# A change to a kernel

A Trainium2 kernel in raw Bass. Each change is traced through the code before it is run; then its result is given, and at the end why.

## The inputs

From the reference program:

~~~python
kernel_name = 'mk_conv_seq_d2_conv_nhwc512_17ea09'
~~~

The reference program's inputs, by name, type and shape:

~~~text
x: float32 [8, 32, 32, 512]
L0_conv_gn_scale: float32 [512]
L0_conv_gn_bias: float32 [512]
L0_conv_w_qkv: float32 [512, 1536]
L0_conv_b_qkv: float32 [1536]
L0_conv_w_out: float32 [512, 512]
L0_conv_b_out: float32 [512]
L1_conv_ln_g: float32 [512]
L1_conv_ln_b: float32 [512]
L1_conv_wq: float32 [512, 512]
L1_conv_bq: float32 [512]
L1_conv_wv: float32 [512, 512]
L1_conv_bv: float32 [512]
L1_conv_dw_w: float32 [512, 1, 7, 7]
L1_conv_dw_b: float32 [512]
L1_conv_pw_w: float32 [2, 512, 1, 1]
L1_conv_mq_w: float32 [512, 512]
L1_conv_mq_b: float32 [512]
L1_conv_mk_w: float32 [512, 512]
L1_conv_mk_b: float32 [512]
L1_conv_mv_w: float32 [512, 512]
L1_conv_mv_b: float32 [512]
L1_conv_mo_w: float32 [512, 512]
L1_conv_mo_b: float32 [512]
L1_conv_mlp_w: float32 [512, 512]
L1_conv_mlp_b: float32 [512]
~~~

## The kernel

This version passes the check below. Parts that the changes do not touch are left out, as marked.

~~~python
from contextlib import ExitStack
import concourse.bass as bass
from concourse import mybir
F32 = mybir.dt.float32
F32R = mybir.dt.float32r
ACT = mybir.ActivationFunctionType
ALU = mybir.AluOpType
AX = mybir.AxisListType.X
P = 128
B = 8
TOK = 1024
C = 512
CT = C // P
TT = TOK // P
NH = 8
HD = C // NH
HALF = TOK // 2
HW = 32
GRID = 16
NS = GRID * GRID
KS = 7
PADW = HW + KS - 1
SB_START = 16512
SB_END = 229344
class Region:
    def __init__(self, nc, start, end):
        self.nc, self.at, self.end = nc, start, end
    def take(self, name, shape, dt=F32):
        size = 4
        for n in shape[1:]:
            size *= n
        size = (size + 31) // 32 * 32
        assert self.at + size <= self.end, (name, self.at + size - self.end)
        t = self.nc.alloc_sbuf_tensor_at(name, shape, dt, offset=self.at)
        self.at += size
        return t
def raw(ap):
    return ap.bitcast(F32)
def own_half(h):
    return slice(HD * (h % 2), HD * (h % 2) + HD)
def other_half(h):
    return slice(HD * (1 - h % 2), HD * (1 - h % 2) + HD)
def v_hi(tile):
    return tile.rearrange("p (q f d) -> p q f d", q=NH // 2, f=4)[:, :, 0:4:3, :]
def v_lo(tile):
    return tile.rearrange("p (q f d) -> p q f d", q=NH // 2, f=4)[:, :, 1:3, :]
def by_head(ap):
    return ap.rearrange("p (q e d) -> p q e d", q=NH // 2, e=2)
def make_identity(pool, ident, done):
    pool.memset(ident[:], 0.0).then_inc(done, 1)
    pool.wait_ge(done, 1)
    pool.affine_select(out=ident[:], in_=ident[:], compare_op=ALU.not_equal, fill=1.0, base=0,
                       pattern=[[-1, P]], channel_multiplier=1).then_inc(done, 1)
def layer0(nc, x, gn_scale, gn_bias, w_qkv, b_qkv, w_out, b_out, x2, n_images=B):
    NB = TOK // 256
    U = NH * TT
    QSCALE = 1.0 / HD
    with ExitStack() as ctx:
        def sem(name):
            return ctx.enter_context(nc.semaphore("a_" + name))
        ps = ctx.enter_context(nc.psum_tensor("a_ps", [P, 8, 512], F32))
        R = Region(nc, SB_START, SB_END)
# ... lines 63 to 83 left out
        qs = R.take("a_qs", [P, 2, TOK], F32R)
# ... lines 85 to 91 left out
        S = Region(nc, split, SB_END)
        xh = S.take("a_xh", [P, CT, TOK], F32R)
        xl = S.take("a_xl", [P, CT, TOK], F32R)
        S = Region(nc, v_at, v_at + 32768)
# ... lines 96 to 100 left out
        W = Region(nc, v_at, v_at + 32768)
        wq_raw = W.take("a_wq_raw", [P, CT, 3 * C])
        wo_raw = W.take("a_wo_raw", [P, CT, C])
        W = Region(nc, work, split)
# ... lines 105 to 118 left out
        staged, score, max_ok, exp_ok = sem("staged"), sem("score"), sem("max_ok"), sem("exp_ok")
        tr_ps, ph_ok, pl_ok, inv_ok = sem("tr_ps"), sem("ph_ok"), sem("pl_ok"), sem("inv_ok")
# ... lines 121 to 132 left out
        STAGE = 5
        AVERAGE_AT = 2
        POWER_AT = 3
        mv = small[:, 8:16].rearrange("p (c m) -> p c m", m=2)
        def turn_tile(pe, t):
            for c in range(CT):
                mm = pe.transpose(ps[:, t % 4, c * P:(c + 1) * P], xtok[:, t, c * P:(c + 1) * P], ident[:])
            return mm
        def keep_tile(act, t):
            return act.activation(xt[:, :, t * P:(t + 1) * P], ps[:, t % 4, :].rearrange("p (c n) -> p c n", c=CT),
                                  ACT.Copy)
        def average(pe):
            return pe.matmul(ps[:, 0, 0:8], group[:], small[:, 0:8], start=True, stop=True)
        def stats(dve, s):
            for c in range(CT):
                dve.bn_stats(bn[:, c, s, :], xt[:, c, s * HALF:(s + 1) * HALF]).then_inc(bn_ok, 1)
        def moments(dve, link):
            dve.wait_ge(bn_ok, 2 * CT)
            for c in range(CT):
                dve.bn_aggr(mv[:, c, :], bn[:, c, :, :].rearrange("p s k -> p (s k)")).then_inc(bn_ag, 1)
            dve.wait_ge(bn_ag, CT)
            link(dve.tensor_tensor(small[:, 16:20], mv[:, :, 0], mv[:, :, 0], ALU.mult))
            dve.tensor_copy(small[:, 0:4], mv[:, :, 0]).then_inc(st_ok, 1)
            dve.tensor_tensor(small[:, 4:8], small[:, 16:20], mv[:, :, 1], ALU.add).then_inc(st_ok, 1)
        def variance(dve, link):
            dve.wait_ge(st_ps, 1)
            link(dve.tensor_copy(small[:, 20:28], ps[:, 0, 0:8]))
            link(dve.tensor_tensor(small[:, 28:32], small[:, 20:24], small[:, 20:24], ALU.mult))
            link(dve.tensor_tensor(small[:, 28:32], small[:, 24:28], small[:, 28:32], ALU.subtract))
            dve.tensor_scalar(small[:, 28:32], small[:, 28:32], 0.0, 1e-6, ALU.max, ALU.add).then_inc(var_ok, 1)
        def affine(dve, link):
            dve.wait_ge(rstd_ok, 1)
            link(dve.tensor_tensor(small[:, 32:36], small[:, 32:36], vec[:, 0:4], ALU.mult))
            link(dve.tensor_tensor(small[:, 36:40], small[:, 20:24], small[:, 32:36], ALU.mult))
            link(dve.tensor_tensor(small[:, 36:40], vec[:, 4:8], small[:, 36:40], ALU.subtract))
        def normalise(dve, c):
            return dve.tensor_scalar(xt[:, c, :], xt[:, c, :], small[:, 32 + c:33 + c], small[:, 36 + c:37 + c],
                                     ALU.mult, ALU.add)
        def high(act, c):
            return act.activation(xh[:, c, :], xt[:, c, :], ACT.Copy)
        def low(dve, c):
            return dve.tensor_tensor(xl[:, c, :], xt[:, c, :], raw(xh[:, c, :]), ALU.subtract)
        def project(pe, g):
            kind, m, s = groups[g]
            for k in range(CT):
                if kind == "qk":
                    w, n = slice(m * P, (m + 1) * P), slice(s * HALF, (s + 1) * HALF)
                    pairs = ((wqh[:, k, w], xh[:, k, n]), (wqh[:, k, w], xl[:, k, n]), (wql[:, k, w], xh[:, k, n]))
                else:
                    w, n = slice(2 * C, 3 * C), slice(m * P, (m + 1) * P)
                    pairs = ((xh[:, k, n], wqh[:, k, w]), (xh[:, k, n], wql[:, k, w]), (xl[:, k, n], wqh[:, k, w]))
                for e, (a, b) in enumerate(pairs):
                    mm = pe.matmul(ps[:, g % 8, :], a, b, start=k == 0 and e == 0, stop=k == CT - 1 and e == 2)
            return mm
        EARLY = 2
        with nc.Block() as block:
            @block.sync
            def _(sp):
                for t in range(TT):
                    sp.dma_start(xtok[:, t, :], x[0, t * P:(t + 1) * P, :]).then_inc(x_ld[t], 16)
                sp.dma_start(rows[0:4, :], gn_scale.rearrange("(t p) -> t p", p=P)).then_inc(ld, 16)
                sp.dma_start(rows[4:8, :], gn_bias.rearrange("(t p) -> t p", p=P)).then_inc(ld, 16)
                sp.dma_start(rows[8:20, :], b_qkv.rearrange("(t p) -> t p", p=P)).then_inc(ld, 16)
                for k in range(CT):
                    sp.dma_start(wq_raw[:, k, :], w_qkv[k * P:(k + 1) * P, :]).then_inc(wq_ld[k], 16)
                sp.dma_start(wo_raw[:], w_out.rearrange("(t p) n -> p t n", p=P)).then_inc(wo_ld, 16)
                sp.dma_start(bo_raw[:], b_out.partition_broadcast(P)).then_inc(wo_ld, 16)
# ... lines 200 to 215 left out
            def _(act):
                for t in range(TT):
                    act.wait_ge(xt_ps, t + 1)
                    keep_tile(act, t).then_inc(xt_sb, 1)
                for k in range(CT):
                    act.wait_ge(wq_ld[k], 16)
                    act.activation(wqh[:, k, :], wq_raw[:, k, :], ACT.Copy).then_inc(spl, 1)
                    act.wait_ge(xn_ok, k + 1)
                    high(act, k).then_inc(xh_ok, 1)
                act.wait_ge(wo_ld, 32)
                act.activation(woh[:], wo_raw[:], ACT.Copy).then_inc(spl, 1)
# ... lines 227 to 252 left out
                def link(ins):
                    steps[0] += 1
                    ins.then_inc(chain, 1)
                    dve.wait_ge(chain, steps[0])
# ... lines 257 to 280 left out
        def image(i, after=None):
            with nc.Block() as block:
                @block.sync
                def _(sp):
                    for h in range(NH):
                        p, j = h // 2, h % 2
                        sp.wait_ge(qk_sb, 4 if p == 0 else 4 + 4 * p)
                        if h >= 2:
                            sp.wait_ge(score, TT * (h - 1))
                        for half in range(2):
                            rows_ = slice(HD * half, HD * half + HD)
                            sp.dma_start(raw(qs[rows_, j, :]), qk[own_half(h), p, :]).then_inc(s_ld[j], 16)
                            sp.dma_start(raw(kl[rows_, j, :]), qk[own_half(h), CT + p, :]).then_inc(s_ld[j], 16)
                    if after is not None:
                        for j in range(2):
                            sp.wait_ge(s_ld[j], 64 * (NH // 2))
                        for t in range(TT):
                            sp.dma_start(xtok[:, t, :], after[i, t * P:(t + 1) * P, :]).then_inc(x_ld[t], 16)
                    sp.wait_ge(tr_ps, 2 * U)
                    for t in range(TT):
                        sp.dma_start(tok[:, t, :], x[i, t * P:(t + 1) * P, :]).then_inc(r_ld[t], 16)
# ... lines 302 to 306 left out
                def _(pe):
# ... lines 308 to 313 left out
                    def turn(tiles):
                        if after is not None:
                            for t in tiles:
                                pe.wait_ge(x_ld[t], 16)
                                if t >= 4:
                                    pe.wait_ge(xt_sb, t - 3)
                                turn_tile(pe, t).then_inc(xt_ps, 1)
                    pe.wait_ge(qk_sb, n_qk)
                    pe.wait_ge(vl_ok, n_v)
                    for i_ in range(U + 7):
# ... lines 324 to 343 left out
                        if i_ < U:
# ... lines 345 to 350 left out
                            for kb in range(2):
# ... lines 352 to 355 left out
                                mm = pe.matmul(bank, q_, kl[:, j, n], start=False, stop=True)
                            mm.then_inc(score, 1)
                        if 2 <= i_ < U + 2:
                            u = i_ - 2
                            pe.wait_ge(exp_ok, u + 1)
                            for g in range(2):
# ... lines 362 to 364 left out
                                for kk in range(4):
                                    kt = 4 * g + kk
                                    mm = pe.transpose(ps[:, 4 + n % 2, kk * P:(kk + 1) * P],
                                                      prob[:, u % 2, kt * P:(kt + 1) * P], ident[:])
                                mm.then_inc(tr_ps, 1)
                        if i_ == U + 2:
                            turn(range(4))
# ... lines 372 to 395 left out
                def _(act):
# ... lines 397 to 407 left out
                    for i_ in range(U + 7):
# ... lines 409 to 420 left out
                        if 2 <= i_ < U + 2:
                            u = i_ - 2
                            b = u // 2
                            for g in range(2):
                                n = 2 * u + g
                                act.wait_ge(tr_ps, n + 1)
                                if b >= 2:
                                    act.wait_ge(av_ps, b - 1)
# ... lines 429 to 431 left out
                        if i_ < U:
                            act.wait_ge(max_ok, i_ + 1)
                            if i_ >= 2:
                                act.wait_ge(tr_ps, 2 * i_ - 2)
                            act.activation(prob[:, i_ % 2, :], ps[:, 2 * (i_ % 2):2 * (i_ % 2) + 2, :]
                                           .rearrange("p a b -> p (a b)"), ACT.Exp,
# ... lines 438 to 452 left out
                def _(dve):
                    steps = [0]
                    def link(ins):
                        steps[0] += 1
                        ins.then_inc(chain, 1)
                        dve.wait_ge(chain, steps[0])
# ... lines 459 to 463 left out
                    for i_ in range(U + 7):
                        if i_ < U:
                            dve.wait_ge(score, i_ + 1)
                            dve.tensor_reduce(neg_max[:, i_:i_ + 1], ps[:, 2 * (i_ % 2):2 * (i_ % 2) + 2, :]
                                              .rearrange("p a b -> p (a b)"), AX, ALU.max, negate=True).then_inc(max_ok, 1)
# ... lines 469 to 516 left out
                def _(pool):
                    def stage(h, parts):
                        j, n = h % 2, STAGE * h
                        hi = kh[:, j, :]
                        if 0 in parts:
                            pool.wait_ge(s_ld[j], 64 * (h // 2 + 1))
                            pool.tensor_scalar(hi, raw(qs[:, j, :]), 1.0, 0.0, ALU.mult, ALU.add).then_inc(staged, 1)
                            pool.wait_ge(staged, n + 1)
                            pool.tensor_tensor(qs[HD:P, j, :], raw(qs[HD:P, j, :]), raw(hi[HD:P, :]), ALU.subtract)\
# ... lines 526 to 566 left out
def layer1(nc, x2, ln_g, ln_b, wq, bq, wv, bv, dw_w, dw_b, pw_w, mq_w, mq_b, mk_w, mk_b, mv_w, mv_b,
           mo_w, mo_b, mlp_w, mlp_b, out, n_images=B):
    NK = NS
    KT = NK // P
    QG = 4
    GR = TT // QG
    U = NH * GR
    SLOTS = 4
    DIAGS = 16
    DVE_TAPS = [29, 29, 28, 28]
    SOLO = 20
# ... lines 578 to 586 left out
    with ExitStack() as ctx:
        def sem(name):
            return ctx.enter_context(nc.semaphore("b_" + name))
        ps = ctx.enter_context(nc.psum_tensor("b_ps", [P, 8, 512], F32))
        R = Region(nc, SB_START, SB_END)
# ... lines 592 to 623 left out
        l_at = R.at
        xh, xl, ln = [], [], []
        for s in range(2):
            xh.append(R.take(f"b_xh{s}", [P, CT, C], F32R))
            ln.append(Region(nc, R.at, SB_END).take(f"b_ln{s}", [P, CT, C]))
            xl.append(R.take(f"b_xl{s}", [P, CT, C], F32R))
        t_at = R.at
        assert t_at + 16384 <= SB_END
        qpad = Region(nc, q_at, l_at).take("b_qpad", [P, CT, PADW * PADW])
        E = Region(nc, t_at, SB_END)
        acc = E.take("b_acc", [P, CT, NS])
        o = E.take("b_o", [P, CT, NS])
        diag = E.take("b_diag", [P, DIAGS, P])
        E = Region(nc, t_at, SB_END)
        ith = E.take("b_it_hi", [P, KT, 2, NK], F32R)
        itl = E.take("b_it_lo", [P, KT, 2, NK], F32R)
        hat = E.take("b_hat", [P, TT, NS])
        E = Region(nc, t_at, SB_END)
        xy = E.take("b_xy", [P, 2, NS])
        hx = E.take("b_hx", [P, NS])
        E = Region(nc, x_at, q_at)
        kch = E.take("b_kc_hi", [P, CT, NK], F32R)
        kcl = E.take("b_kc_lo", [P, CT, NK], F32R)
        vh = E.take("b_v_hi", [P, KT, C], F32R)
        vl = E.take("b_v_lo", [P, KT, C], F32R)
        E = Region(nc, l_at, t_at)
        kh = E.take("b_kh", [P, SLOTS, NK], F32R)
        kl = E.take("b_kl", [P, SLOTS, NK], F32R)
        prob = E.take("b_prob", [P, 2, QG, NK])
        qs = E.take("b_qs", [P, SLOTS, TOK], F32R)
        E = Region(nc, t_at, SB_END)
        ph = E.take("b_ph", [P, 2, KT, 512], F32R)
        pl = E.take("b_pl", [P, 2, KT, 512], F32R)
        z = Region(nc, l_at + 16384, t_at).take("b_z", [P, TT, C])
        E = Region(nc, t_at, SB_END)
        zn = E.take("b_zn", [P, 2, C])
        zh = E.take("b_zh", [P, 2, CT, P], F32R)
        zl = E.take("b_zl", [P, 2, CT, P], F32R)
        ot = E.take("b_ot", [P, 2, C])
        W = Region(nc, q_at, SB_END)
        raws = {n: W.take(f"b_{n}_raw", [P, CT, C]) for n in ("mq", "mk", "mv", "mo", "wq", "wv", "mlp")}
        wqt = W.take("b_wq_t", [P, CT, C])
        wvt = W.take("b_wv_t", [P, CT, C])
# ... lines 667 to 672 left out
        z_ld = [sem(f"z_ld{t}") for t in range(TT)]
        s_ld = [sem(f"s_ld{j}") for j in range(SLOTS)]
        o_st = [sem(f"o_st{j}") for j in range(2)]
        (bn_ok, bn_ag, var_ok, rstd_ok, ln1, ln_ok, xh_ok, xl_ok, pad_ok, q_ps, q_sb, dg_ok, dg_used, tap,
         gelu_ok, qh_ps, qh_sb, ql_sb, off_ps, tanh_ok, xy_ok, hx_ok, hy_ok, hat_ok, it_ps, ih_ok, il_ok, k_ps, k_sb,
         kl_sb, v_ps, vh_ok, vl_ok, score, max_ok, exp_ok, inv_ok, sc_ok, tr_ps, ph_ok, pl_ok, av_ps, ah_ok, al_ok,
         mo_ps, z1_ok, z_ok, zvar, zrstd, zn_ok, zt_ps, zh_ok, zl_ok, ml_ps, y_ok, ge_ok, out_ok, chain) = singles = [
            sem(n) for n in (
                "bn_ok bn_ag var_ok rstd_ok ln1 ln_ok xh_ok xl_ok pad_ok q_ps q_sb dg_ok dg_used tap "
                "gelu_ok qh_ps qh_sb ql_sb off_ps tanh_ok xy_ok hx_ok hy_ok hat_ok it_ps ih_ok il_ok k_ps k_sb "
                "kl_sb v_ps vh_ok vl_ok score max_ok exp_ok inv_ok sc_ok tr_ps ph_ok pl_ok av_ps ah_ok al_ok "
                "mo_ps z1_ok z_ok zvar zrstd zn_ok zt_ps zh_ok zl_ok ml_ps y_ok ge_ok out_ok chain").split()]
# ... lines 685 to 689 left out
        N_LD = 15
        def centre(dve, t):
            return dve.scalar_tensor_tensor(ln[t // 4][:, t % 4, :], xs[:, t, :], mv[:, t, 0:1], lng[:],
                                            ALU.subtract, ALU.mult)
        def scale(dve, t):
            here = ln[t // 4][:, t % 4, :]
            return dve.scalar_tensor_tensor(here, here, rstd[:, t:t + 1], lnb[:], ALU.mult, ALU.add)
        def high(act, t):
            return act.activation(xh[t // 4][:, t % 4, :], ln[t // 4][:, t % 4, :], ACT.Copy)
        def low(dve, t):
            return dve.tensor_tensor(xl[t // 4][:, t % 4, :], ln[t // 4][:, t % 4, :], raw(xh[t // 4][:, t % 4, :]),
                                     ALU.subtract)
        def three(pe, bank, left, right, first, last):
            (lh, ll), (rh, rl) = left, right
            for e, (a, b) in enumerate(((lh, rh), (lh, rl), (ll, rh))):
                mm = pe.matmul(bank, a, b, start=first and e == 0, stop=last and e == 2)
            return mm
        def project(pe, s, c, k):
            n = slice(c * P, (c + 1) * P)
            return three(pe, ps[:, 4 * s + c, :], (xh[s][:, k, n], xl[s][:, k, n]),
                         (wh["wq"][:, k, :], wl["wq"][:, k, :]), k == 0, k == CT - 1)
        EARLY = 2
# ... lines 712 to 876 left out
        QH_BANK = (4, 5, 6, 0, 1, 2, 4, 5)
        IT_BANK = (7, 3)
        K_BANK = (6, 0, 1, 2)
        V_BANK = (7, 6)
        STATS_AT = {0: (0,), 1: (1, 2), 2: (3, 4), 7: (5,), 8: (6, 7)}
        POWER_AT = (2, 9)
        NORM_AT = 3
        def image(i, after=None):
            with nc.Block() as block:
                @block.sync
                def _(sp):
                    def q_copies(h):
                        j = h % SLOTS
                        sp.dma_start(raw(qs[0:HD, j, :]), raw(qh[own_half(h), h // 2, :])).then_inc(s_ld[j], 16)
                        sp.dma_start(raw(qs[HD:P, j, :]), raw(ql[own_half(h), h // 2, :])).then_inc(s_ld[j], 16)
                    def k_copies(h):
                        j = h % SLOTS
                        for half in range(2):
                            rows_ = slice(HD * half, HD * half + HD)
                            sp.dma_start(raw(kh[rows_, j, :]), raw(kch[own_half(h), h // 2, :])).then_inc(s_ld[j], 16)
                            sp.dma_start(raw(kl[rows_, j, :]), raw(kcl[own_half(h), h // 2, :])).then_inc(s_ld[j], 16)
                    sp.wait_ge(qh_ps, 2 * CT)
                    for h in range(SLOTS):
                        sp.wait_ge(qh_sb, 2 * (h // 2) + 2)
                        sp.wait_ge(ql_sb, 2 * (h // 2) + 2)
                        q_copies(h)
                    for h in range(SLOTS):
                        sp.wait_ge(k_sb, h // 2 + 1)
                        sp.wait_ge(kl_sb, h // 2 + 1)
                        k_copies(h)
                    sp.wait_ge(qh_sb, 2 * CT)
                    sp.wait_ge(ql_sb, 2 * CT)
                    sp.wait_ge(k_sb, CT)
                    sp.wait_ge(kl_sb, CT)
                    for h in range(SLOTS, NH):
                        sp.wait_ge(score, GR * (h - SLOTS + 1))
                        q_copies(h)
                        k_copies(h)
                    for t in range(TT):
                        sp.wait_ge(score, GR * (NH - SLOTS + t // 2 + 1))
                        sp.dma_start(z[:, t, :], x2[i, t * P:(t + 1) * P, :]).then_inc(z_ld[t], 16)
                    if after is not None:
                        sp.wait_ge(av_ps, U)
                        for t in range(TT):
                            sp.dma_start(xs[:, t, :], after[i, t * P:(t + 1) * P, :]).then_inc(x_ld[t], 16)
                    for t in range(TT):
                        sp.wait_ge(out_ok, t + 1)
                        sp.dma_start(out[i, t * P:(t + 1) * P, :], ot[:, t % 2, :]).then_inc(o_st[t % 2], 16)
                    for t in range(2):
                        sp.wait_ge(o_st[t], 16 * (TT // 2))
                @block.tensor
                def _(pe):
# ... lines 929 to 942 left out
                        src = qpad[:, c, :].rearrange("p (y x) -> p y x", x=PADW)[
                            :, dy:dy + 2 * GRID - 1:2, dx:dx + 2 * GRID - 1:2]
                        mm = pe.matmul(ps[:, c, 0:NS], diag[:, e % DIAGS, :], src, start=first, stop=last)
                        mm.then_inc(dg_used, 1)
                    def queries(groups):
                        for g in groups:
                            if g >= 6:
                                pe.wait_ge(qh_sb, g - 5)
                                pe.wait_ge(ql_sb, g - 5)
                            m, s = g // 2, g % 2
                            n = slice(m * P, (m + 1) * P)
                            for k in range(CT):
                                mm = three(pe, ps[:, QH_BANK[g], :], (wh["wqm"][:, k, n], wl["wqm"][:, k, n]),
                                           (xh[s][:, k, :], xl[s][:, k, :]), k == 0, k == CT - 1)
                            mm.then_inc(qh_ps, 1)
                    pe.wait_ge(q_sb, 2 * CT)
                    queries(range(3))
                    for c in range(2):
                        for k in range(CT):
# ... lines 962 to 968 left out
                    pe.wait_ge(tanh_ok, 1)
                    for st in range(KT):
                        n = slice(st * P, (st + 1) * P)
                        for t in range(TT):
# ... lines 973 to 975 left out
                    queries(range(6, 8))
                    pe.wait_ge(ih_ok, KT)
                    pe.wait_ge(il_ok, KT)
                    for m in range(CT):
                        pe.wait_ge(qh_sb, m + 3)
                        pe.wait_ge(ql_sb, m + 3)
                        n = slice(m * P, (m + 1) * P)
                        for f in range(4):
                            e, st = f // 2, f % 2
                            mm = three(pe, ps[:, K_BANK[m], 0:NK], (wh["wvk"][:, f, n], wl["wvk"][:, f, n]),
                                       (ith[:, st, e, :], itl[:, st, e, :]), f == 0, f == 3)
                        mm.then_inc(k_ps, 1)
                    for r in range(KT):
                        if r == 1:
                            pe.wait_ge(k_sb, 1)
                            pe.wait_ge(kl_sb, 1)
                        n = slice(r * P, (r + 1) * P)
                        for f in range(4):
                            e, st = f // 2, f % 2
                            mm = three(pe, ps[:, V_BANK[r], :], (ith[:, st, e, n], itl[:, st, e, n]),
                                       (wh["wvv"][:, f, :], wl["wvv"][:, f, :]), f == 0, f == 3)
                        mm.then_inc(v_ps, 1)
                    pe.wait_ge(k_sb, CT)
                    pe.wait_ge(kl_sb, CT)
                    pe.wait_ge(qh_sb, 2 * CT)
                    pe.wait_ge(ql_sb, 2 * CT)
                    def output(u):
                        h = u // GR
                        if u == 0:
                            pe.wait_ge(vh_ok, KT)
                            pe.wait_ge(vl_ok, KT)
                        if u >= 2:
                            pe.wait_ge(ah_ok, u - 1)
                            pe.wait_ge(al_ok, u - 1)
                        pe.wait_ge(pl_ok, 2 * u + 2)
                        n = slice(h // 2 * P, h // 2 * P + P)
                        for kt in range(KT):
                            mm = three(pe, ps[:, 6 + u % 2, :], (vh[:, kt, n], vl[:, kt, n]),
                                       (ph[:, u % 2, kt, :], pl[:, u % 2, kt, :]), kt == 0, kt == KT - 1)
                        mm.then_inc(av_ps, 1)
                    def scores(u):
                        h, g = u // GR, u % GR
                        j = h % SLOTS
                        if g == 0:
                            pe.wait_ge(s_ld[j], 96 * (h // SLOTS + 1))
                        if u >= 2:
                            pe.wait_ge(exp_ok, QG * (u - 1))
                        for t in range(QG):
                            dst = ps[:, 2 * (u % 2) + t // 2, (t % 2) * NK:(t % 2 + 1) * NK]
                            q_ = qs[:, j, (QG * g + t) * P:(QG * g + t + 1) * P]
                            pe.matmul(dst, q_, kh[:, j, :], start=True, stop=False)
                            mm = pe.matmul(dst, q_, kl[:, j, :], start=False, stop=True)
                        mm.then_inc(score, 1)
                    def transposes(u):
                        pe.wait_ge(sc_ok, QG * (u + 1))
                        for kt in range(KT):
                            if u >= 1:
                                pe.wait_ge(pl_ok, 2 * u - 1 + kt)
                            for t in range(QG):
                                mm = pe.transpose(ps[:, 4 + kt, t * P:(t + 1) * P],
                                                  prob[:, u % 2, t, kt * P:(kt + 1) * P], ident[:])
                            mm.then_inc(tr_ps, 1)
                    for n in range(U + 4):
                        if n < U:
                            scores(n)
                        if n >= 4:
                            output(n - 4)
                        if 2 <= n < U + 2:
                            transposes(n - 2)
                    for t in range(TT + 2):
                        if t < TT:
                            if t >= 2:
                                pe.wait_ge(z1_ok, t - 1)
                            n = slice(t * P, (t + 1) * P)
                            for k in range(CT):
                                if t == 0:
                                    pe.wait_ge(ah_ok, 2 * GR * (k + 1))
                                    pe.wait_ge(al_ok, 2 * GR * (k + 1))
                                mm = three(pe, ps[:, t % 2, :], (qh[:, k, n], ql[:, k, n]),
                                           (wh["mo"][:, k, :], wl["mo"][:, k, :]), k == 0, k == CT - 1)
# ... lines 1056 to 1082 left out
                def _(act):
                    def diagonal(e):
                        c, n = pe_taps[e]
                        act.activation(diag[:, e % DIAGS, :], ident[:], ACT.Copy, scale=dww[:, c, n:n + 1])\
                           .then_inc(dg_ok, 1)
# ... lines 1088 to 1090 left out
                        act.wait_ge(ln_ok, t + 1)
                        high(act, 4 + t).then_inc(xh_ok, 1)
                    for e in range(DIAGS, len(pe_taps)):
                        act.wait_ge(dg_used, e - DIAGS + 1)
                        diagonal(e)
                    for c in range(CT):
                        act.wait_ge(tap, taps_upto[c])
                        act.activation(o[:, c, :], acc[:, c, :], ACT.Gelu).then_inc(gelu_ok, 1)
                    def query(g):
                        m, s = g // 2, g % 2
                        act.wait_ge(qh_ps, g + 1)
                        act.activation(qh[:, m, :].rearrange("p (c s) -> p s c", s=2)[:, s, :], ps[:, QH_BANK[g], :],
                                       ACT.Identity, bias=bqm[:, m:m + 1]).then_inc(qh_sb, 1)
                    act.wait_ge(tap, len(taps))
                    query(0)
                    act.wait_ge(off_ps, 1)
                    act.activation(xy[:].rearrange("p k n -> p (k n)"), ps[:, 7, :], ACT.Tanh).then_inc(tanh_ok, 1)
                    query(1)
                    act.wait_ge(xy_ok, 3)
# ... lines 1110 to 1119 left out
                    for g in range(2, 6):
                        query(g)
                    for st in range(KT):
                        act.wait_ge(it_ps, st + 1)
                        act.activation(ith[:, st, :, :], ps[:, IT_BANK[st], :].rearrange("p (r e) -> p e r", e=2),
                                       ACT.Copy).then_inc(ih_ok, 1)
                    for g in range(6, 8):
                        query(g)
                    for m in range(CT):
                        act.wait_ge(k_ps, m + 1)
                        act.activation(kch[:, m, :], ps[:, K_BANK[m], 0:NK], ACT.Identity, bias=bkm[:, m:m + 1])\
                            .then_inc(k_sb, 1)
                    for r in range(KT):
                        act.wait_ge(v_ps, r + 1)
                        act.activation(vh[:, r, :], ps[:, V_BANK[r], :], ACT.Copy).then_inc(vh_ok, 1)
                    def output(u):
                        h, g = u // GR, u % GR
                        act.wait_ge(av_ps, u + 1)
                        act.activation(qh[own_half(h), h // 2, g * 512:(g + 1) * 512],
                                       ps[own_half(h), 6 + u % 2, :], ACT.Copy).then_inc(ah_ok, 1)
                    def transposes(u):
                        for kt in range(KT):
                            n = KT * u + kt
                            act.wait_ge(tr_ps, n + 1)
                            if u >= 2:
                                act.wait_ge(av_ps, u - 1)
                            act.activation(ph[:, u % 2, kt, :], ps[:, 4 + kt, :], ACT.Copy).then_inc(ph_ok, 1)
                    def exponents(u):
                        act.wait_ge(max_ok, u + 1)
                        if u >= 2:
                            act.wait_ge(tr_ps, KT * (u - 1))
                        for t in range(QG):
                            c = QG * u + t
                            act.activation(prob[:, u % 2, t, :],
                                           ps[:, 2 * (u % 2) + t // 2, (t % 2) * NK:(t % 2 + 1) * NK], ACT.Exp,
                                           bias=neg_max[:, c:c + 1], accum_out=row_sum[:, c:c + 1]).then_inc(exp_ok, 1)
                    for n in range(U + 4):
                        if n >= 4:
                            output(n - 4)
                        if 2 <= n < U + 2:
                            transposes(n - 2)
                        if n < U:
                            exponents(n)
                    for t in range(1, TT + 2):
                        if t <= TT:
                            u = t - 1
                            act.wait_ge(zt_ps, u + 1)
                            if u >= 2:
                                act.wait_ge(ml_ps, u - 1)
                            act.activation(zh[:, u % 2, :, :], ps[:, 2 + u % 2, :].rearrange("p (k q) -> p k q", k=CT),
                                           ACT.Copy).then_inc(zh_ok, 1)
                        w = t - NORM_AT - 1
                        if after is not None and 0 <= w < 4:
# ... lines 1173 to 1179 left out
                def _(dve):
                    steps = [0]
                    def link(ins):
                        steps[0] += 1
                        ins.then_inc(chain, 1)
                        dve.wait_ge(chain, steps[0])
# ... lines 1186 to 1194 left out
                    def convolve(upto):
                        nonlocal done
                        while done < upto:
                            c, n = taps[done]
                            if tap_before[done]:
                                dve.wait_ge(tap, tap_before[done])
                            if n is None:
                                dve.wait_ge(dg_used, pe_upto[c])
                                dve.tensor_tensor(acc[:, c, :], ps[:, c, 0:NS], acc[:, c, :], ALU.add).then_inc(tap, 1)
                                done += 1
                                continue
                            if n == 0:
                                dve.wait_ge(q_sb, CT + c + 1)
                            dy, dx = n // KS, n % KS
                            src = qpad[:, c, :].rearrange("p (y x) -> p y x", x=PADW)[
                                :, dy:dy + 2 * GRID - 1:2, dx:dx + 2 * GRID - 1:2]
                            dst = acc[:, c, :].rearrange("p (y x) -> p y x", x=GRID)
                            if n == 0:
                                dve.tensor_scalar(dst, src, dww[:, c, n:n + 1], vec[:, 28 + c:29 + c], ALU.mult,
                                                  ALU.add).then_inc(tap, 1)
                            else:
                                dve.scalar_tensor_tensor(dst, src, dww[:, c, n:n + 1], dst, ALU.mult, ALU.add)\
                                   .then_inc(tap, 1)
                            done += 1
# ... lines 1219 to 1222 left out
                            dve.wait_ge(q_ps, g + 1 - EARLY)
                        inside = qpad[:, c, :].rearrange("p (y x) -> p y x", x=PADW)[
                            :, KS // 2 + 16 * s:KS // 2 + 16 * s + 16, KS // 2:KS // 2 + HW]
                        dve.tensor_tensor(inside, ps[:, g, :].rearrange("p (y x) -> p y x", x=HW),
                                          bqw[:].rearrange("p (y x) -> p y x", x=HW), ALU.add).then_inc(q_sb, 1)
                        if s == 1 and c < CT - 1:
                            convolve(SOLO * (c + 1) // (CT - 1))
                    convolve(len(taps))
                    def query(g):
                        m, s = g // 2, g % 2
                        here = (slice(None), m)
                        dve.wait_ge(qh_sb, g + 1)
                        dve.scalar_tensor_tensor(ql[here].rearrange("p (c s) -> p s c", s=2)[:, s, :],
                                                 ps[:, QH_BANK[g], :], bqm[:, m:m + 1],
                                                 raw(qh[here]).rearrange("p (c s) -> p s c", s=2)[:, s, :],
                                                 ALU.add, ALU.subtract).then_inc(ql_sb, 1)
                    query(0)
                    dve.wait_ge(tanh_ok, 1)
                    dve.tensor_tensor(xy[:], xy[:], refs[:], ALU.add).then_inc(xy_ok, 1)
# ... lines 1242 to 1252 left out
                    for g in range(2, 6):
                        query(g)
                    for st in range(KT):
                        dve.wait_ge(ih_ok, st + 1)
                        dve.tensor_tensor(itl[:, st, :, :], ps[:, IT_BANK[st], :].rearrange("p (r e) -> p e r", e=2),
                                          raw(ith[:, st, :, :]), ALU.subtract).then_inc(il_ok, 1)
                    for g in range(6, 8):
                        query(g)
                    for m in range(CT):
                        dve.wait_ge(k_sb, m + 1)
                        dve.scalar_tensor_tensor(kcl[:, m, :], ps[:, K_BANK[m], 0:NK], bkm[:, m:m + 1],
                                                 raw(kch[:, m, :]), ALU.add, ALU.subtract).then_inc(kl_sb, 1)
                    for r in range(KT):
                        dve.wait_ge(vh_ok, r + 1)
                        dve.tensor_tensor(vl[:, r, :], ps[:, V_BANK[r], :], raw(vh[:, r, :]), ALU.subtract)\
                           .then_inc(vl_ok, 1)
                    def output(u):
                        h, g = u // GR, u % GR
                        here = (own_half(h), h // 2, slice(g * 512, (g + 1) * 512))
                        dve.wait_ge(ah_ok, u + 1)
                        dve.tensor_tensor(ql[here], ps[own_half(h), 6 + u % 2, :], raw(qh[here]), ALU.subtract)\
                           .then_inc(al_ok, 1)
                    def inverses(u):
                        dve.wait_ge(exp_ok, QG * (u + 1))
                        dve.reciprocal(row_inv[:, QG * u:QG * u + QG], row_sum[:, QG * u:QG * u + QG])\
                           .then_inc(inv_ok, 1)
                    def maxima(u):
                        dve.wait_ge(score, u + 1)
                        dve.tensor_reduce(neg_max[:, QG * u:QG * u + QG],
                                          ps[:, 2 * (u % 2):2 * (u % 2) + 2, :].rearrange("p a (b k) -> p (a b) k", b=2),
                                          AX, ALU.max, negate=True).then_inc(max_ok, 1)
                    def transposes(u):
                        for kt in range(KT):
                            dve.wait_ge(ph_ok, KT * u + kt + 1)
                            dve.tensor_tensor(pl[:, u % 2, kt, :], ps[:, 4 + kt, :], raw(ph[:, u % 2, kt, :]),
                                              ALU.subtract).then_inc(pl_ok, 1)
                    for n in range(U + 4):
                        if 1 <= n < U + 1:
                            inverses(n - 1)
                        if n < U:
                            maxima(n)
                        if n >= 4:
                            output(n - 4)
                        if 2 <= n < U + 2:
                            transposes(n - 2)
                    for t in range(TT + 2):
                        if t < TT:
                            dve.wait_ge(mo_ps, t + 1)
                            dve.wait_ge(z_ok, t + 1)
                            dve.tensor_tensor(z[:, t, :], ps[:, t % 2, :], z[:, t, :], ALU.add).then_inc(z1_ok, 1)
                            dve.wait_ge(z1_ok, t + 1)
# ... lines 1304 to 1354 left out
                    def residual(t):
                        pool.wait_ge(z_ld[t], 16)
                        pool.tensor_tensor(z[:, t, :], z[:, t, :], bmo[:], ALU.add).then_inc(z_ok, 1)
                        pool.wait_ge(z_ok, t + 1)
# ... lines 1359 to 1384 left out
_INS = ["x", "L0_conv_gn_scale", "L0_conv_gn_bias", "L0_conv_w_qkv", "L0_conv_b_qkv", "L0_conv_w_out", "L0_conv_b_out",
# ... lines 1386 to 1388 left out
def build(nc, a, out, n_images=B):
    x2 = nc.dram_tensor("x2", [B, TOK, C], F32, kind="Internal").ap()
    l0 = [a["L0_conv_" + n] for n in ("gn_scale", "gn_bias", "w_qkv", "b_qkv", "w_out", "b_out")]
    layer0(nc, a["x"].rearrange("b h w c -> b (h w) c"), *l0, x2, n_images)
    l1 = {n: a["L1_conv_" + n] for n in ("ln_g", "ln_b", "wq", "bq", "wv", "bv", "dw_w", "dw_b", "pw_w", "mq_w", "mq_b",
                                         "mk_w", "mk_b", "mv_w", "mv_b", "mo_w", "mo_b", "mlp_w", "mlp_b")}
    l1["dw_w"] = l1["dw_w"].rearrange("c o y x -> c (o y x)")
    l1["pw_w"] = l1["pw_w"].rearrange("k c y x -> k (c y x)")
    layer1(nc, x2, *l1.values(), out.rearrange("b h w c -> b (h w) c"), n_images)
def kernel(**inputs):
# ... lines 1399 to 1403 left out
    for name in _INS:
        arr = _np.ascontiguousarray(inputs[name])
        arrays[f"in_{name}"] = arr
        args[name] = nc.dram_tensor(f"in_{name}", arr.shape, mybir.dt.from_np(arr.dtype), kind="ExternalInput").ap()
    out = nc.dram_tensor("out_0", (B, HW, HW, C), F32, kind="ExternalOutput").ap()
# ... lines 1409 to 1412 left out
~~~

## The check

Each version is built for the chip and then run in the instruction-level simulator with its race detector on. The run must end, and the outputs must be finite and agree with the reference within bounds. A version can fail by a data race, a semaphore race, a deadlock, NaN or inf, wrong values, a read of memory that it has not written, or a refusal by the build. The simulator fills memory that was never written with NaN and refuses most reads of bytes that still belong to an earlier tile.

## Change 1, to the kernel above

~~~diff
--- before.py
+++ after.py
@@ -647,14 +647,14 @@
         vh = E.take("b_v_hi", [P, KT, C], F32R)
         vl = E.take("b_v_lo", [P, KT, C], F32R)
         E = Region(nc, l_at, t_at)
+        qs = E.take("b_qs", [P, SLOTS, TOK], F32R)
         kh = E.take("b_kh", [P, SLOTS, NK], F32R)
         kl = E.take("b_kl", [P, SLOTS, NK], F32R)
         prob = E.take("b_prob", [P, 2, QG, NK])
-        qs = E.take("b_qs", [P, SLOTS, TOK], F32R)
         E = Region(nc, t_at, SB_END)
         ph = E.take("b_ph", [P, 2, KT, 512], F32R)
         pl = E.take("b_pl", [P, 2, KT, 512], F32R)
-        z = Region(nc, l_at + 16384, t_at).take("b_z", [P, TT, C])
+        z = Region(nc, l_at, l_at + 16384).take("b_z", [P, TT, C])
         E = Region(nc, t_at, SB_END)
         zn = E.take("b_zn", [P, 2, C])
         zh = E.take("b_zh", [P, 2, CT, P], F32R)
@@ -895,11 +895,12 @@
                             rows_ = slice(HD * half, HD * half + HD)
                             sp.dma_start(raw(kh[rows_, j, :]), raw(kch[own_half(h), h // 2, :])).then_inc(s_ld[j], 16)
                             sp.dma_start(raw(kl[rows_, j, :]), raw(kcl[own_half(h), h // 2, :])).then_inc(s_ld[j], 16)
+                    sp.wait_ge(qh_ps, CT)
+                    for h in range(SLOTS):
+                        sp.wait_ge(qh_sb, CT + h // 2 + 1)
+                        sp.wait_ge(ql_sb, CT + h // 2 + 1)
+                        q_copies(h)
                     sp.wait_ge(qh_ps, 2 * CT)
-                    for h in range(SLOTS):
-                        sp.wait_ge(qh_sb, 2 * (h // 2) + 2)
-                        sp.wait_ge(ql_sb, 2 * (h // 2) + 2)
-                        q_copies(h)
                     for h in range(SLOTS):
                         sp.wait_ge(k_sb, h // 2 + 1)
                         sp.wait_ge(kl_sb, h // 2 + 1)
@@ -949,7 +950,7 @@
                             if g >= 6:
                                 pe.wait_ge(qh_sb, g - 5)
                                 pe.wait_ge(ql_sb, g - 5)
-                            m, s = g // 2, g % 2
+                            s, m = g // CT, g % CT
                             n = slice(m * P, (m + 1) * P)
                             for k in range(CT):
                                 mm = three(pe, ps[:, QH_BANK[g], :], (wh["wqm"][:, k, n], wl["wqm"][:, k, n]),
@@ -1097,7 +1098,7 @@
                         act.wait_ge(tap, taps_upto[c])
                         act.activation(o[:, c, :], acc[:, c, :], ACT.Gelu).then_inc(gelu_ok, 1)
                     def query(g):
-                        m, s = g // 2, g % 2
+                        s, m = g // CT, g % CT
                         act.wait_ge(qh_ps, g + 1)
                         act.activation(qh[:, m, :].rearrange("p (c s) -> p s c", s=2)[:, s, :], ps[:, QH_BANK[g], :],
                                        ACT.Identity, bias=bqm[:, m:m + 1]).then_inc(qh_sb, 1)
@@ -1229,7 +1230,7 @@
                             convolve(SOLO * (c + 1) // (CT - 1))
                     convolve(len(taps))
                     def query(g):
-                        m, s = g // 2, g % 2
+                        s, m = g // CT, g % CT
                         here = (slice(None), m)
                         dve.wait_ge(qh_sb, g + 1)
                         dve.scalar_tensor_tensor(ql[here].rearrange("p (c s) -> p s c", s=2)[:, s, :],
~~~

### Trace

1. Hunks in order.
 - Hunk 1: `qs` moves to the front of the `l_at..t_at` region, `kh`, `kl`, `prob` follow it, and `z` moves from `l_at + 16384` to `l_at`.
 - Hunk 2 (sync): the first q copies wait for `qh_ps` 4, then `qh_sb` and `ql_sb` at `CT + h // 2 + 1`. The wait for `qh_ps` 8 now stands before the k copies.
 - Hunks 3, 4 and 5 (PE, ACT, DVE): group g now means s = g // 4, m = g % 4. Banks `QH_BANK[g]` are unchanged.

2. Addresses, relative to `l_at`. `xh0` is 4·512·4 = 8192 bytes at 0. The `ln0` region starts at 8192 and `xl0` has the same bytes. `xh1` is at 16384, and `ln1`/`xl1` at 24576. `t_at` is 32768. New layout: `qs` takes 0..16384 (four slots of 4096), `kh` 16384..20480, `kl` 20480..24576, `prob` 24576..32768. The total is unchanged and fits exactly. `z` takes 8·512·4 = 16384 bytes at 0..16384, which its Region bound permits.

3. Do early q copies overwrite live projection operands? They write `qs`, over `xh0`/`xl0`. Groups 0..3 are now s = 0, and their matmuls are the query reads of `xh[0]` and `xl[0]`. `mm.then_inc(qh_ps, 1)` sits on the last matmul of each group, and the Trainium skill (TensorE) says matmuls complete in program order. So `qh_ps` 4 means those reads are finished. The earlier `project` reads precede `pe.wait_ge(q_sb, 2 * CT)`. Groups 4..7 read `xh[1]`/`xl[1]` only, bytes 16384 and up. This closes on `sp.wait_ge(qh_ps, CT)`.

4. Is each copied q plane complete? Head 0 needs m = 0 with both s values, groups 0 and 4. Group 4 raises `qh_sb` to 5, and the wait is 4 + 0 + 1 = 5. Heads 2 and 3 need m = 1, groups 1 and 5, and wait for 6. `ql_sb` has the same counts. Heads 4..7 come after the waits for 8. All three engines decode g in the same way, and weights, bias and the interleaved destination use the decoded m and s. Closed.

5. Bank reuse: group 6 reuses bank 4 after `qh_sb`/`ql_sb` 1 (group 0), and group 7 reuses bank 5 after 2. `K_BANK[0]` = 6 waits for 3 (group 2), `K_BANK[1]` = 0 waits for 4 (group 3). These depend on g alone and hold. The query outputs now touch all four m planes sooner, but ACT passes `act.wait_ge(tap, len(taps))` before `query(0)`, so convolution reads of `qpad` are over even if it shares bytes with `qh`.

6. k copies write `kh`/`kl` over `xh1`. `sp.wait_ge(qh_ps, 2 * CT)` now precedes them, so all reads of `xh1` are done. `prob` over `xl1` is first written in `exponents(0)`, behind `max_ok`, behind `score`, behind `s_ld`, hence behind those copies. Closed.

7. Does `z` overwrite live `qs`? `z[:, t, :]` is 2048 bytes, so tiles 2j and 2j+1 occupy slot j. For t = 0 the wait is `score` ≥ 2·(4+0+1) = 10, when head 4, the last user of slot 0, has finished. For t = 4 (slot 2) it is 14, head 6. For t = 7 it is 16. The `z` load is safe against `qs`.

8. What else writes 0..16384 while `z` is live? `image(i, after)` has a prefetch: sync loads `xs` from `after` once `av_ps` reaches U, and `STATS_AT`, `POWER_AT`, `NORM_AT = 3` spread the next image's layer norm over the tail loop. ACT has, in that loop, `w = t - NORM_AT - 1` and `if after is not None and 0 <= w < 4:`. The next block's first `high` calls on ACT are `high(act, 4 + t)`, so it expects tiles 0..3 of `xh` to be made already. Those tiles belong to `ln[0]`/`xh[0]`/`xl[0]`, since every helper indexes `t // 4`. The bodies at 1173..1179 and the DVE tail from 1304 are left out, but the printed guard and the `4 + t` start fit only tiles 0..3 prepared in the tail.

9. Before the change those writes fell on `kh`, `kl` and `prob`, dead once attention is finished, while `z` lived over `xh1`/`xl1`. Now `xh[0][:, w]` is exactly `z[:, w]`, and `ln[0][:, w]` at 8192 + 2048w is exactly `z[:, 4 + w]`. With B = 8 images, `after` is not None for most images, presumably all but the last.

10. Timing by hand. By `NORM_AT` = 3 and ACT's one-step lag, `centre(dve, 0)` falls around tail trip 3. It writes bytes 8192..10240, which are `z[:, 4, :]`. At trip 3 DVE has waited `z_ok` ≥ 4, which covers residual tiles 0..3 only. Tile 4 is loaded by `sp.dma_start(z[:, t, :], ...)` with `z_ld[4]`, then updated by `pool.tensor_tensor(z[:, t, :], z[:, t, :], bmo[:], ALU.add)`. DVE's matching wait, `dve.wait_ge(z_ok, t + 1)` = 5, comes only at trip 4. Does another printed edge order Pool's tile 4 update with that DVE write? The `xs` load waits for `av_ps`, which says nothing about Pool's tile 4 update or `z_ld[4]`. No printed edge does so.

11. Even if Pool finishes first, trip 4 executes `dve.tensor_tensor(z[:, t, :], ps[:, t % 2, :], z[:, t, :], ALU.add)` for t = 4 on bytes now holding normalised data of the next image. The residual is lost and the output is wrong. Conversely the sum overwrites `ln[0][:, 0]`, which ACT's `high` reads. ACT's write of `xh[0][:, 0]` also falls on `z[:, 0]`; the last reader of `z[:, 0]` is left out, so that part stays open.

12. Ranking. The query regrouping and the `qs`/`kh`/`prob` placement hold. The move of `z` onto the buffers that receive the next image's first four tiles does not. The first expected report is an unordered pair on SBUF, the DVE layer norm write against the Pool residual or its DMA load for tile 4, in the first layer 1 image that prefetches. Wrong values would follow if every such pair happened to be ordered by unseen waits. The forecast is a data race.

Verdict before the run: it fails with a data race (chance of passing: 5 in 100).

### Result

The version failed with a data race.

~~~text
RaceCondition: Single-core race (core 0)
READ(b_z_8444) without proper synchronization with prior op WRITE(b_ln0_8420) which is DVE instruction #2831, but this READ is only synchronized with DVE instructions through #2830.
Prior Instruction I-11423 : DVE TensorScalarPtr wait:S[b_rstd_ok]>=1 out=[dt.float32@b_ln0_8420_set:[[2048, 128], [1, 512]]] in=[dt.float32@b_ln0_8420_set:[[2048, 128], [1, 512]], dt.float32@b_rstd_8409_set:[[8, 128], [1, 1]], dt.float32@b_lnb_8394_set:[[512, 128], [1, 512]]] op0=AluOpType.mult reverse0=False op1=AluOpType.add reverse1=False apply_transpose=False is_tensor_scalar_addr=False is_scalar_tensor_tensor=True is_tensor_tensor_scan=False negate_second_output=False  update:S[b_ln_ok]++1
Current Instruction I-11428 : DVE TensorTensor wait:S[b_z_ok]>=5 out=[dt.float32@b_z_8444_set+2048:[[4096, 128], [1, 512]]] in=[dt.float32@b_ps_set:[[4096, 128], [1, 512]], dt.float32@b_z_8444_set+2048:[[4096, 128], [1, 512]]] op=AluOpType.add  update:S[b_z1_ok]++1
~~~

## Trying a fix

Steps 9 and 11 found it: I-11423 is `scale` writing `b_ln0` tile 0, I-11428 the `z_ok` >= 5 sum reading `b_z`+2048 elements, tile 4. This repair keeps `z` off the prefetched half. Consuming s = 1 first frees the upper half for `qs`, so `z`'s printed waits fit again.

~~~diff
--- before.py
+++ after.py
@@ -648,12 +648,12 @@
         vl = E.take("b_v_lo", [P, KT, C], F32R)
         E = Region(nc, l_at, t_at)
-        qs = E.take("b_qs", [P, SLOTS, TOK], F32R)
         kh = E.take("b_kh", [P, SLOTS, NK], F32R)
         kl = E.take("b_kl", [P, SLOTS, NK], F32R)
         prob = E.take("b_prob", [P, 2, QG, NK])
+        qs = E.take("b_qs", [P, SLOTS, TOK], F32R)
         E = Region(nc, t_at, SB_END)
         ph = E.take("b_ph", [P, 2, KT, 512], F32R)
         pl = E.take("b_pl", [P, 2, KT, 512], F32R)
-        z = Region(nc, l_at, l_at + 16384).take("b_z", [P, TT, C])
+        z = Region(nc, l_at + 16384, t_at).take("b_z", [P, TT, C])
         E = Region(nc, t_at, SB_END)
         zn = E.take("b_zn", [P, 2, C])
@@ -951,5 +951,5 @@
                                 pe.wait_ge(qh_sb, g - 5)
                                 pe.wait_ge(ql_sb, g - 5)
-                            s, m = g // CT, g % CT
+                            s, m = 1 - g // CT, g % CT
                             n = slice(m * P, (m + 1) * P)
                             for k in range(CT):
@@ -1099,5 +1099,5 @@
                         act.activation(o[:, c, :], acc[:, c, :], ACT.Gelu).then_inc(gelu_ok, 1)
                     def query(g):
-                        s, m = g // CT, g % CT
+                        s, m = 1 - g // CT, g % CT
                         act.wait_ge(qh_ps, g + 1)
                         act.activation(qh[:, m, :].rearrange("p (c s) -> p s c", s=2)[:, s, :], ps[:, QH_BANK[g], :],
@@ -1231,5 +1231,5 @@
                     convolve(len(taps))
                     def query(g):
-                        s, m = g // CT, g % CT
+                        s, m = 1 - g // CT, g % CT
                         here = (slice(None), m)
                         dve.wait_ge(qh_sb, g + 1)
~~~

`qs` and `z` share 16384..32768 as before, with unchanged score waits. Groups 0..3 now finish `xh[1]`/`xl[1]`, so `qh_ps` 4 permits the q copies there; `qh_ps` 8 frees `xh[0]` for `kh`/`kl`. The prefetch's writes to `ln[0]`/`xh[0]`/`xl[0]` again meet only dead `kh`, `kl`, `prob`. Counts, banks and the 32768-byte total stay. The risk is a left-out line that uses the old group order; the failing run had already passed attention, so it weighs little. Chance of passing: 91 in 100.

The patched version passed the check.

The pass confirms that this layout, with s = 1 consumed first, is free of the reported overlap in the simulator; the patched version was not run on a chip. The patch cures the fault and adds no wait. It gives up the first hunk, both moves of `qs` and `z`, and keeps the regrouping by s and the early q copies. All edits ran together, so none is proven alone.

## Why change 1 failed

The rule is that a DVE read needs a wait or an explicit drain covering an earlier DVE write of the same bytes. It comes from the message, and the Trainium skill (VectorE) agrees: the DRAIN after every DVE op does not make such a read safe.

Before the change, placement protected these lines, since `z` shared no byte with the prefetched tiles.

A chip would be harmed too (not run): two live values share bytes, so a DVE wait alone would still let the sum read next-image data.

The trace in hindsight. The forecast was right. Steps 8 to 11 decided it, through "`ln[0][:, w]` at 8192 + 2048w is exactly `z[:, 4 + w]`". Step 12 is false in "the DVE layer norm write against the Pool residual or its DMA load for tile 4". The reported pair is the DVE `scale` write against the DVE sum for t = 4, which step 11 treated only as a source of wrong values.

Steps 8 and 10 rested on left-out tail lines for the timing. The result settles that the layer norm write precedes that sum. Whether Pool's access also races in the failing version stays open. The patched version lacks that overlap too, because its `z` starts at `l_at` + 16384.

To carry over. When a buffer moves inside an overlaid region, list every tile that shares its new bytes, including the next image's prefetched ones, and check lifetimes as well as waits, even between two instructions on DVE.
